# A change to a kernel

A Trainium2 kernel in raw Bass. Each change is traced through the code before it is run; then its result is given, and at the end why.

## The inputs

From the reference program:

~~~python
kernel_name = 'mk_decoder_preln_d1_seqx_r2_2b562a'
~~~

The reference program's inputs, by name, type and shape:

~~~text
x: float32 [2, 2048, 512]
ctx_1024: float32 [2, 128, 512]
mask_SxS2_bk0: bool [2048, 128]
L0_attn_w_fc: float32 [512, 512]
L0_attn_w_proj: float32 [512, 512]
L0_attn_ln_g: float32 [512]
L0_attn_ln_b: float32 [512]
L0_xattn_Wq: float32 [512, 1024]
L0_xattn_Wk: float32 [512, 1024]
L0_xattn_Wv: float32 [512, 1024]
L0_xattn_Wo: float32 [1024, 512]
L0_ffn_gate_w: float32 [512, 32]
L0_ffn_shared_gate_w: float32 [512, 1024]
L0_ffn_shared_up_w: float32 [512, 1024]
L0_ffn_shared_down_w: float32 [1024, 512]
L0_ffn_routed_gate_w: float32 [32, 512, 1024]
L0_ffn_routed_up_w: float32 [32, 512, 1024]
L0_ffn_routed_down_w: float32 [32, 1024, 512]
~~~

## The kernel

This version passes the check below. Parts that the changes do not touch are left out, as marked.

~~~python
from contextlib import ExitStack
import concourse.bass as bass
from concourse import mybir
TOK, C, P = 4096, 512, 128
NB = 2
KC = C // P
TILES = TOK // P
GT = 4
GTOK = GT * P
GROUPS = TOK // GTOK
EPS = 1e-5
class Link:
# ... lines 13 to 19 left out
    link(nc.vector.tensor_single_scalar(t.bitcast(I32), v.bitcast(I32), 1, op=ALU.logical_shift_right))
    link(nc.vector.tensor_scalar(y.bitcast(I32), t.bitcast(I32), -1.0, float(0x5F3759DF), ALU.mult, ALU.add))
    for _ in range(4):
        link(nc.vector.scalar_tensor_tensor(out=t, in0=y, scalar=-0.5, in1=y, op0=ALU.mult, op1=ALU.mult))
        link(nc.vector.tensor_tensor(t, t, v, ALU.mult))
        link(nc.vector.scalar_tensor_tensor(out=y, in0=t, scalar=1.5, in1=y, op0=ALU.add, op1=ALU.mult))
def split_matmuls(nc, out, a, b, first, last):
    nc.tensor.matmul(out, a[0], b[0], start=first, stop=False)
    nc.tensor.matmul(out, a[0], b[1], start=False, stop=False)
    return nc.tensor.matmul(out, a[1], b[0], start=False, stop=last)
def self_attention(nc, ident, stats, x, w_fc, w_proj, ln_g, ln_b, x1, mybir, bass, ExitStack):
    F32, F32R, I32 = mybir.dt.float32, mybir.dt.float32r, mybir.dt.int32
    ALU, ACT = mybir.AluOpType, mybir.ActivationFunctionType
    NH = C // P
    S = C * C // P
    SC = S // P
    NPAIR = SC // 2
    STEPS = NH * NPAIR
    LAG = 3
    RING = 4
    x_t = x.rearrange("(t p) c -> p t c", p=P)
    x1_t = x1.rearrange("(t p) c -> p t c", p=P)
    with ExitStack() as ctx:
        sb = lambda n, s, d=F32: ctx.enter_context(nc.sbuf_tensor("a_" + n, s, d))
        ps = lambda n, s: ctx.enter_context(nc.psum_tensor("a_" + n, s, F32))
        sem = lambda n: ctx.enter_context(nc.semaphore("a_" + n))
        kH, kL = (sb(n, [P, SC, P], F32R) for n in ("kH", "kL"))
        vH, vL = (sb(n, [P, SC, P], F32R) for n in ("vH", "vL"))
        qH, qL = (sb(n, [P, 2, NH, GTOK], F32R) for n in ("qH", "qL"))
# ... lines 49 to 53 left out
        var, var1, var2, r1, r2, up, off, scale, shift = (sb(n, [P, GT]) for n in "v v1 v2 r1 r2 up off scale shift".split())
        r, p = sb("r", [P, 2, 2, GTOK]), sb("p", [P, 2, 2, GTOK])
        pH, pL = (sb(n, [P, RING, 2, GTOK], F32R) for n in ("pH", "pL"))
# ... lines 57 to 59 left out
        pX, pT = ps("pX", [P, GTOK]), ps("pT", [P, GT, P])
# ... lines 61 to 110 left out
        def _(pool):
# ... lines 112 to 115 left out
            def body(g, first, last):
                for j in range(STEPS):
# ... lines 118 to 120 left out
                    nc.gpsimd.tensor_tensor(pL[:, j % RING, :, :], p[:, j % 2, :, :], pH[:, j % RING, :, :].bitcast(F32),
                                            ALU.subtract).then_inc(s["low"], 1)
            groups(pool, body)
        @block.scalar
        def _(act):
# ... lines 126 to 132 left out
            def normalize(G, t):
                if t == 0:
                    act.wait_ge(s["own"], LINKS * (G + 1))
                    if not (isinstance(G, int) and G == 0):
                        act.wait_ge(s["xt"], NH * G)
                scaled(qn[:, t, :], G, t, scale, shift).then_inc(s["normed"], 1)
            def add_base(G, t):
                if t == 0 and not (isinstance(G, int) and G < 2):
                    act.wait_ge(s["o1"], NH * (G - 1))
                scaled(base[:, bass.ds(G % 2, 1), t, :].rearrange("p o c -> p (o c)"), G, t, up, off).then_inc(s["based"], 1)
            def q_high(G, h):
                act.wait_ge(s["qt"], G * NH + h + 1)
                high(qH[:, bass.ds(G % 2, 1), h, :].rearrange("p o c -> p (o c)"), pX[:, :]).then_inc(s["qH"], 1)
# ... lines 146 to 158 left out
            def body(g, first, last):
                for j in range(STEPS):
                    n = STEPS * g + j
                    h, c = divmod(j, NPAIR)
                    act.wait_ge(s["score"], n + 1)
# ... lines 164 to 188 left out
        def _(dve):
            v = nc.vector
            def row_stats(G, t):
                if t == 0:
                    dve.wait_ge(s["x_in0"], 16 * (G + 1))
# ... lines 194 to 201 left out
            def both(link, ps, own, op):
                op(ps)
                link(op(own))
# ... lines 205 to 235 left out
            def q_affine(G, h):
                dve.wait_ge(s["xt"], G * NH + h + 1)
                v.tensor_scalar(pX[:, :], pX[:, :], gT[:, h:h + 1], bT[:, h:h + 1], ALU.mult, ALU.add).then_inc(s["qt"], 1)
            def q_low(G, h):
                dve.wait_ge(s["qH"], G * NH + h + 1)
                at = (slice(None), bass.ds(G % 2, 1), h, slice(None))
                v.tensor_tensor(qL[at].rearrange("p o c -> p (o c)"), pX[:, :], qH[at].rearrange("p o c -> p (o c)").bitcast(F32),
                                ALU.subtract).then_inc(s["qL"], 1)
            def split_low(low, high, source, n, made, count):
                dve.wait_ge(made, n + 1)
                at = (slice(None), slice(n * KC, (n + 1) * KC), slice(None))
                v.tensor_tensor(low[at], source.rearrange("p (a c) -> p a c", a=KC), high[at].bitcast(F32), ALU.subtract).then_inc(count, 1)
# ... lines 248 to 259 left out
            def add_out(k, g, h, early):
# ... lines 261 to 264 left out
                v.tensor_tensor(o1[:, h % 2, :, :], pT[:, :, :],
                                base[:, bass.ds(g % 2, 1), :, h * P:(h + 1) * P].rearrange("p o t c -> p (o t) c"),
                                ALU.add).then_inc(s["o1"], 1)
# ... lines 268 to 271 left out
            def body(g, first, last):
                link = None if last else Link(dve, s["own"], LINKS * (g + 1))
                for j in range(STEPS):
# ... lines 275 to 283 left out
                    v.tensor_tensor(p[:, j % 2, :, :], r[:, j % 2, :, :], pS[j % 2][:, :, :], ALU.mult).then_inc(s["p"], 1)
# ... lines 285 to 306 left out
        def _(pe):
            def x_transpose(G, h):
                if h == 0:
                    pe.wait_ge(s["normed"], GT * G + GT)
# ... lines 311 to 314 left out
                m.then_inc(s["xt"], 1)
# ... lines 316 to 319 left out
            pe.wait_ge(s["ident"], 1)
# ... lines 321 to 347 left out
            def body(g, first, last):
                for j in range(STEPS):
# ... lines 350 to 356 left out
                    for i in range(2):
                        m = 2 * c + i
                        at = (slice(None), bass.ds(g % 2, 1), h, slice(None))
                        last_m = split_matmuls(nc, pS[j % 2][:, i, :], (kH[:, m, :], kL[:, m, :]),
                                               tuple(q[at].rearrange("p o c -> p (o c)") for q in (qH, qL)), True, True)
                    last_m.then_inc(s["score"], 1)
# ... lines 363 to 379 left out
def wait(eng, sem, value):
    if not (isinstance(value, int) and value <= 0):
        eng.wait_ge(sem, value)
def split_weights(nc, ctx, tag, parts, mybir):
# ... lines 384 to 391 left out
    def load(sp, start=0, stop=len(parts)):
        for n in range(start, stop):
            src = parts[n][0]
            wait(sp, low_done, n + 1 - SLOTS)
            sp.dma_start(shaped(stage[:, n % SLOTS, :], src), src).then_inc(arrived[n % SLOTS], 16)
    def high(act, start=0, stop=len(parts)):
        for n in range(start, stop):
            src, hi, _ = parts[n]
            act.wait_ge(arrived[n % SLOTS], 16 * (n // SLOTS + 1))
            nc.scalar.activation(hi, shaped(stage[:, n % SLOTS, :], hi), mybir.ActivationFunctionType.Copy).then_inc(high_done, 1)
    def low(dve, start=0, stop=len(parts)):
        for n in range(start, stop):
            src, hi, lo = parts[n]
            dve.wait_ge(high_done, n + 1)
            nc.vector.tensor_tensor(lo, shaped(stage[:, n % SLOTS, :], lo), hi.bitcast(F32),
                                    mybir.AluOpType.subtract).then_inc(low_done, 1)
# ... lines 408 to 416 left out
def cross_attention(nc, ident, stats, x1, ctx_in, mask, Wq, Wk, Wv, Wo, x2, mybir, bass, ExitStack):
    F32, F32R, U8 = mybir.dt.float32, mybir.dt.float32r, mybir.dt.uint8
    ALU, ACT, AX = mybir.AluOpType, mybir.ActivationFunctionType, mybir.AxisListType
    HD = 64
    INNER = Wq.shape[1]
    NPAIR = INNER // P
    KEYS = ctx_in.shape[1]
    SCALE = HD ** -0.5
# ... lines 425 to 428 left out
    HALF = SUB // 2
    x1_t = x1.rearrange("(t p) c -> p t c", p=P)
    x2_t = x2.rearrange("(t p) c -> p t c", p=P)
    with ExitStack() as keep:
# ... lines 433 to 438 left out
        with ExitStack() as ctx:
            sb = lambda n, s, d=F32: ctx.enter_context(nc.sbuf_tensor("b_" + n, s, d))
            ps = lambda n, s: ctx.enter_context(nc.psum_tensor("b_" + n, s, F32))
# ... lines 442 to 476 left out
            def _(act):
# ... lines 478 to 483 left out
                for j in range(NPAIR):
# ... lines 485 to 489 left out
                    wait(act, s[f"k_out{j % 2}"], 32 * (j // 2))
# ... lines 491 to 500 left out
            def _(dve):
# ... lines 502 to 506 left out
                for j in range(NPAIR):
# ... lines 508 to 512 left out
                    wait(dve, s[f"k_out{j % 2}"], 32 * (j // 2))
                    sub(k1[1][:, j % 2, :], pK[j % 2][:, 1, :], k1[0][:, j % 2, :]).then_inc(s["kL"], 1)
                dve.wait_ge(s["zero"], 4)
                for n in range(2 * NB):
# ... lines 517 to 519 left out
                    for i in range(2):
                        at = (slice(None), b, slice(half * NPAIR // 2, (half + 1) * NPAIR // 2), i, slice(i * HD, (i + 1) * HD))
# ... lines 522 to 524 left out
            def _(pe):
# ... lines 526 to 533 left out
                for j in range(NPAIR):
                    wait(pe, s["kL"], j - 1)
                    for a in range(KC):
                        at = (slice(None), a, slice(j * P, (j + 1) * P))
# ... lines 538 to 540 left out
                for n in range(2 * NB):
                    wait(pe, s["vL"], n - 1)
                    b, half = divmod(n, 2)
                    for a in range(KC):
                        at = (slice(None), a, slice(half * INNER // 2, (half + 1) * INNER // 2))
                        m = split_matmuls(nc, pV[n % 2][:, :, :, :].rearrange("p a i d -> p (a i d)"), (cH[:, a, b, :], cL[:, a, b, :]),
                                          (wvH[at], wvL[at]), a == 0, a == KC - 1)
                    m.then_inc(s["v_ps"], 1)
        with ExitStack() as ctx:
            sb = lambda n, s, d=F32: ctx.enter_context(nc.sbuf_tensor("b_" + n, s, d))
            ps = lambda n, s: ctx.enter_context(nc.psum_tensor("b_" + n, s, F32))
# ... lines 552 to 556 left out
            xH, xL = (sb(n, [P, KC, GTOK], F32R) for n in ("xH", "xL"))
            qH, qL = (sb(n, [P, 2, GTOK], F32R) for n in ("qH", "qL"))
            S = sb("S", [P, 2, SUB, KEYS])
            nm, rs, ri = (sb(n, [P, 2, SUB]) for n in ("nm", "rs", "ri"))
            tH, tL = (sb(n, [KEYS, 2, GTOK], F32R) for n in ("tH", "tL"))
            aH, aL = (sb(n, [P, NPAIR, GTOK], F32R) for n in ("aH", "aL"))
            pQ, pS = ps("pQ", [P, GTOK]), ps("pS", [P, GT, 2, KEYS])
            pT, pO = ps("pT", [KEYS, 2, GTOK]), ps("pO", [P, GTOK])
            pY = [ps(f"pY{i}", [P, C])[:, :] for i in range(2)]
            pX = [y.rearrange("p (a c) -> p a c", c=P) for y in pY]
            s = {n: ctx.enter_context(nc.semaphore("b_" + n)) for n in
                 ("m_in own k_in x_in0 x_in1 r_in0 r_in1 bias normed xt xH xL q_ps qH qL score masked nmax exp rinv prob"
# ... lines 569 to 578 left out
            def _(sp):
# ... lines 580 to 601 left out
                for i in range(GT):
                    wait(sp, s["normed"], i - 1)
                    load(i, i)
                def body(g, b, pb, first, last):
                    if b > pb:
                        sp.wait_ge(s["score"], NPAIR * g)
                        for part, dst in zip(later, (kH, kL)):
                            for i in range(2):
                                row = slice(i * HD, (i + 1) * HD)
# ... lines 611 to 613 left out
                    if not last:
                        for i in range(GT):
                            sp.wait_ge(s["normed"], g * GT + GT + i - 1)
# ... lines 617 to 620 left out
            def _(pool):
                def body(g, b, pb, first, last):
                    for j in range(NPAIR):
                        n = NPAIR * g + j
                        for half in range(2):
                            at = (slice(None), j % 2, slice(half * HALF, (half + 1) * HALF))
                            pool.wait_ge(s["rinv"], 2 * n + half + 1)
                            nc.gpsimd.tensor_tensor(S[at], S[at], ri[at].unsqueeze(2).to_broadcast([P, HALF, KEYS]), ALU.mult).then_inc(s["prob"], 1)
                groups(pool, body)
            @block.scalar
            def _(act):
# ... lines 632 to 641 stand in the diff
                        e = nc.scalar.activation(S[:, j % 2, i, :], S[:, j % 2, i, :], ACT.Exp,
                                                 bias=nm[:, j % 2, i:i + 1], accum_out=rs[:, j % 2, i:i + 1])
                    e.then_inc(s["exp"], 1)
                def t_high(m):
                    act.wait_ge(s["tp"], m + 1)
                    wait(act, s["pv"], m)
                    nc.scalar.activation(tH[:, :, :], pT[:, :, :], ACT.Copy).then_inc(s["tH"], 1)
                def a_high(m, g, j):
                    act.wait_ge(s["pv"], m + 1)
                    wait(act, s["wo"], GT * g)
# ... lines 652 to 670 stand in the diff
                        exps(n, j, 1)
                groups(act, body)
                n = NPAIR * GROUPS
                a_high(n - 2, GROUPS - 1, NPAIR - 2)
                t_high(n - 1)
                a_high(n - 1, GROUPS - 1, NPAIR - 1)
            @block.vector
            def _(dve):
                sub = lambda out, in_, hi: nc.vector.tensor_tensor(out, in_, hi.bitcast(F32), ALU.subtract)
                def norm(g, i):
                    t = g * GT + i
                    at = bass.ds(t, 1)
                    dve.wait_ge(s[f"x_in{i % 2}"], 16 * (g * (GT // 2) + i // 2 + 1))
                    wait(dve, s["xt"], t - 1)
                    nc.vector.tensor_scalar(xn[:, i % 2, :], xb[:, i % 2, :], mv[:, at, 0], rstd[:, at],
                                            ALU.subtract, ALU.mult).then_inc(s["normed"], 1)
                def x_low(t, i):
# ... lines 688 to 694 stand in the diff
                def add_mask(m, g, j):
                    dve.wait_ge(s["score"], m + 1)
                    wait(dve, s["tp"], m - 1)
                    if j == 0:
                        nc.vector.tensor_scalar(bias[:, :, :], mu[:, bass.ds((g % BG) * GT, GT), :],
                                                -1.0, FMAX, ALU.add, ALU.mult).then_inc(s["bias"], 1)
                        dve.wait_ge(s["bias"], g + 1)
                    nc.vector.tensor_tensor(S[:, j % 2, :, :].rearrange("p (t i) k -> p t i k", i=2), pS[:, :, :, :],
                                            bias[:, :, :].unsqueeze(2).to_broadcast([P, GT, 2, KEYS]),
                                            ALU.add).then_inc(s["masked"], 1)
                def maximum(m, j):
                    dve.wait_ge(s["masked"], m + 1)
                    nc.vector.tensor_reduce(nm[:, j % 2, :], S[:, j % 2, :, :], axis=AX.X, op=ALU.max, negate=True).then_inc(s["nmax"], 1)
                def inverse(m, j, half):
                    at = (slice(None), j % 2, slice(half * HALF, (half + 1) * HALF))
                    dve.wait_ge(s["exp"], 2 * m + half + 1)
                    nc.vector.reciprocal(ri[at], rs[at]).then_inc(s["rinv"], 1)
# ... lines 712 to 717 left out
                def add(g, i):
# ... lines 719 to 721 left out
                    nc.vector.tensor_tensor(xr[:, i % 2, :], pY[i % 2], xr[:, i % 2, :], ALU.add).then_inc(s["res"], 1)
# ... lines 723 to 726 left out
                def outputs(g):
                    for i in range(GT):
                        add(g, i)
                        if i:
                            out_stats(g, i - 1)
                    out_stats(g, GT - 1)
                layernorm_stats(nc, Link(dve, s["own"]), stats, KC, mv, var, tmp, rstd, mybir)
                dve.wait_ge(s["m_in"], 16)
                norm(0, 0)
                norm(0, 1)
                for i in range(GT):
# ... lines 738 to 744 stand in the diff
                        add_mask(n, g, j)
                        if j or not first:
# ... lines 747 to 763 stand in the diff
                            for i in {NPAIR - 5: (0, 1), NPAIR - 3: (2, 3)}.get(j, ()):
                                norm(g + 1, i)
                groups(dve, body)
                n = NPAIR * GROUPS
                inverse(n - 1, NPAIR - 1, 1)
                a_low(n - 2, NPAIR - 2)
# ... lines 770 to 773 left out
            def _(pe):
                def x_transpose(t, i, g):
                    pe.wait_ge(s["normed"], t + 1)
                    if i < 2:
                        wait(pe, s["res"], GT * (g - 1))
                    else:
                        pe.wait_ge(s["xL"], t - 1)
                    for a in range(KC):
                        m = nc.tensor.transpose(pX[i % 2][:, a, :], xn[:, i % 2, a * P:(a + 1) * P], ident[:, :])
                    m.then_inc(s["xt"], 1)
                def query(m, j):
                    wait(pe, s["qL"], m)
                    for a in range(KC):
                        at = (slice(None), a, slice(j * P, (j + 1) * P))
                        last = split_matmuls(nc, pQ[:, :], (wqH[at], wqL[at]), (xH[:, a, :], xL[:, a, :]), a == 0, a == KC - 1)
                    last.then_inc(s["q_ps"], 1)
                def scores(m, j):
                    pe.wait_ge(s["qL"], m + 1)
                    wait(pe, s["masked"], m)
                    for t in range(GT):
                        q_at = (slice(None), j % 2, slice(t * P, (t + 1) * P))
                        last = split_matmuls(nc, pS[:, t, :, :], (qH[q_at], qL[q_at]), (kH[:, j, :, :], kL[:, j, :, :]), True, True)
                    last.then_inc(s["score"], 1)
                def p_transpose(m, j):
                    wait(pe, s["tL"], m)
                    for t in range(GT):
                        if t % (GT // 2) == 0:
                            pe.wait_ge(s["prob"], 2 * m + t // (GT // 2) + 1)
                        for i in range(2):
                            last = nc.tensor.transpose(pT[:, i, t * P:(t + 1) * P], S[:, j % 2, 2 * t + i, :], ident[:, :])
                    last.then_inc(s["tp"], 1)
                def values(m, b, j):
                    pe.wait_ge(s["tL"], m + 1)
                    wait(pe, s["aL"], m)
                    for i in range(2):
                        last = split_matmuls(nc, pO[:, :], (vH[:, b, j, i, :], vL[:, b, j, i, :]), (tH[:, i, :], tL[:, i, :]), i == 0, i == 1)
                    last.then_inc(s["pv"], 1)
                def project(g, i):
# ... lines 812 to 815 left out
                    for j in range(NPAIR):
                        if j == NPAIR - 1:
                            pe.wait_ge(s["aL"], NPAIR * g + NPAIR)
                        at = (slice(None), j, slice(i * P, (i + 1) * P))
                        last = split_matmuls(nc, pY[i % 2], (aH[at], aL[at]), (woH[:, j, :], woL[:, j, :]), j == 0, j == NPAIR - 1)
# ... lines 821 to 823 left out
                pe.wait_ge(s["xL"], GT)
                query(0, 0)
                def body(g, b, pb, first, last):
                    if b > pb:
                        pe.wait_ge(s["k_in"], 64 * b)
                    for j in range(NPAIR):
# ... lines 830 to 843 left out
                        if j == NPAIR - 1 and not last:
                            pe.wait_ge(s["xL"], turn + GT)
# ... lines 846 to 859 left out
def shared_experts(nc, ident, stats, x2, gate_w, Wg, Wu, Wd, onehot, xs, base_out, mybir, bass, ExitStack):
    F32, F32R = mybir.dt.float32, mybir.dt.float32r
    ALU, ACT, AX = mybir.AluOpType, mybir.ActivationFunctionType, mybir.AxisListType
    EXP = gate_w.shape[1]
    IC = Wg.shape[1] // P
    x2_t, xs_t, out_t = (a.rearrange("(t p) c -> p t c", p=P) for a in (x2, xs, base_out))
    with ExitStack() as ctx:
        sb = lambda n, s, d=F32: ctx.enter_context(nc.sbuf_tensor("c_" + n, s, d))
# ... lines 868 to 874 stand in the diff
        xr, o3, xo = sb("xr", [P, 2, C]), sb("o3", [P, 2, C]), sb("xo", [P, GT, C])
        xH, xL = (sb(n, [P, KC, GTOK], F32R) for n in ("xH", "xL"))
        sg, h = sb("sg", [P, 2, GTOK]), sb("h", [P, 2, GTOK])
        hH, hL = (sb(n, [P, IC, GTOK], F32R) for n in ("hH", "hL"))
        top, score, first_of = sb("top", [P, GT]), sb("score", [P, GT]), sb("first_of", [P, GT])
        rank = sb("rank", [P, GT, EXP])
# ... lines 881 to 892 stand in the diff
            parts += [(w_v[:, a, :], hi[:, a, :], lo[:, a, :]) for a in range(KC)]
        wd_v = Wd.rearrange("(a p) n -> p a n", p=P)
        parts += [(wd_v[:, a:a + 2, :], wdH[:, a:a + 2, :], wdL[:, a:a + 2, :]) for a in range(0, IC, 2)]
        load_parts, high_parts, low_parts, low_done = split_weights(nc, ctx, "c_", parts, mybir)
        def groups(eng, body):
            body(0, True, False)
# ... lines 899 to 904 left out
        def _(sp):
            def load(t, i):
                sp.dma_start(xb[:, i % 2, :], row(x2_t, t)).then_inc(s[f"x_in{i % 2}"], 16)
            sp.dma_start(rw[:, :, :], gate_w.rearrange("(a p) n -> p a n", p=P)).then_inc(s["g_in"], 16)
# ... lines 909 to 911 left out
            for i in range(2, GT):
                sp.wait_ge(s["normed"], i - 1)
                load(i, i)
            load_parts(sp, KC)
            def body(g, first, last):
                sp.wait_ge(s["xs"], g + 1)
                sp.dma_start(xs_t[:, bass.ds(g * GT, GT), :], xo[:, :, :]).then_inc(s["xs_out"], 16)
                for i in range(GT):
                    t = g * GT + i
                    if not last:
                        sp.wait_ge(s["normed"], t + GT - 1)
                        load(t + GT, i)
                    wait(sp, s["sum"], t - 1)
# ... lines 925 to 932 left out
            sp.wait_ge(s["xs_out"], 16 * GROUPS)
            for i in range(2):
                sp.wait_ge(s[f"out{i}"], 16 * TILES // 2)
        @block.gpsimd
        def _(pool):
            nc.gpsimd.iota(ramp[:, :], pattern=[[-1, EXP]], base=EXP, channel_multiplier=0).then_inc(s["ramp"], 1)
        @block.scalar
        def _(act):
            def x_high(t, i):
# ... lines 942 to 948 stand in the diff
            high_parts(act, KC, 2 * KC)
            def body(g, first, last):
                for i in range(IC):
                    n = IC * g + i
# ... lines 953 to 965 stand in the diff
                    for i in range(GT):
                        x_high(GT * g + GT + i, i)
            groups(act, body)
        @block.vector
        def _(dve):
            sub = lambda out, in_, hi: nc.vector.tensor_tensor(out, in_, hi.bitcast(F32), ALU.subtract)
            def norm(g, i):
                t = g * GT + i
                at = bass.ds(t, 1)
                dve.wait_ge(s[f"x_in{i % 2}"], 16 * (g * (GT // 2) + i // 2 + 1))
                nc.vector.tensor_scalar(x3[:, i, :], xb[:, i % 2, :], mv[:, at, 0], rstd[:, at],
                                        ALU.subtract, ALU.mult).then_inc(s["normed"], 1)
            def x_low(t, i):
                dve.wait_ge(s["xH"], t + 1)
                at = (slice(None), slice(None), slice(i * P, (i + 1) * P))
                sub(xL[at], pX[:, :, :], xH[at]).then_inc(s["xL"], 1)
            def route(g):
                link = Link(dve, s["own"], SL + RL * g)
# ... lines 984 to 992 stand in the diff
                assert link.n == RL
            def scale(g):
                dve.wait_ge(s["score"], g + 1)
                if not (isinstance(g, int) and g == 0):
                    dve.wait_ge(s["xs_out"], 16 * g)
                for i in range(GT):
                    m = nc.vector.tensor_scalar(xo[:, i, :], x3[:, i, :], score[:, i:i + 1], None, ALU.mult)
                m.then_inc(s["xs"], 1)
# ... lines 1001 to 1007 stand in the diff
            norm(0, 0)
            norm(0, 1)
            low_parts(dve, 0, KC)
            for i in range(GT):
                x_low(i, i)
                if i + 2 < GT:
                    norm(0, i + 2)
            low_parts(dve, KC, 2 * KC)
            def body(g, first, last):
                for i in range(IC):
                    n = IC * g + i
                    dve.wait_ge(s["sig"], n + 1)
                    nc.vector.tensor_tensor(sg[:, i % 2, :], sg[:, i % 2, :], pG[i % 2][:, :], ALU.mult).then_inc(s["gated"], 1)
                    dve.wait_ge(s["gated"], n + 1)
# ... lines 1022 to 1030 stand in the diff
                    if first:
                        low_parts(dve, 2 * KC + i // 2, 2 * KC + (i + 1) // 2)
                    if i == IC - 3 and not last:
                        dve.wait_ge(s["xs"], g + 1)
                        norm(g + 1, 0)
                for i in range(GT):
                    if not last:
# ... lines 1038 to 1043 left out
                    wait(dve, s[f"out{i % 2}"], 16 * (g * (GT // 2) + i // 2))
                    nc.vector.tensor_tensor(o3[:, i % 2, :], pD[i % 2][:, :], xr[:, i % 2, :], ALU.add).then_inc(s["sum"], 1)
            groups(dve, body)
        @block.tensor
        def _(pe):
            def x_transpose(t, i):
                pe.wait_ge(s["normed"], t + 1)
                wait(pe, s["xL"], t)
                for a in range(KC):
                    m = nc.tensor.transpose(pX[:, a, :], x3[:, i, a * P:(a + 1) * P], ident[:, :])
                m.then_inc(s["xt"], 1)
            for i in range(GT):
                x_transpose(i, i)
            def hidden(out, wH, wL, i, count):
                for a in range(KC):
                    at = (slice(None), a, slice(i * P, (i + 1) * P))
# ... lines 1060 to 1070 stand in the diff
                if first:
                    pe.wait_ge(s["rL"], 1)
                    pe.wait_ge(low_done, KC)
                for i in range(IC):
                    n = IC * g + i
                    wait(pe, s["h"], n - 1)
# ... lines 1077 to 1085 stand in the diff
                        x_transpose(t + GT, i)
                    if first and i == 0:
                        pe.wait_ge(low_done, len(parts))
                    wait(pe, s["sum"], t - 1)
                    for c in range(IC):
                        if i == 0:
                            pe.wait_ge(s["hL"], IC * g + c + 1)
                        at = (slice(None), c, slice(i * P, (i + 1) * P))
                        m = split_matmuls(nc, pD[i % 2][:, :], (hH[at], hL[at]), (wdH[:, c, :], wdL[:, c, :]), c == 0, c == IC - 1)
                    m.then_inc(s["down"], 1)
            groups(pe, body)
def routing_tables(nc, onehot, index, table, weights, mybir, ExitStack):
    F32, BF, I32 = mybir.dt.float32, mybir.dt.bfloat16, mybir.dt.int32
    ALU, AX = mybir.AluOpType, mybir.AxisListType
    EXP = onehot.shape[2]
    NSLOT, NIDX = table.shape[2], index.shape[1]
    with ExitStack() as ctx:
        sb = lambda n, s, d=F32: ctx.enter_context(nc.sbuf_tensor("r_" + n, s, d))
        ps = lambda n, s: ctx.enter_context(nc.psum_tensor("r_" + n, s, F32))
        tri, ones = sb("tri", [P, P], BF), sb("ones", [P, P], BF)
        rampi, lanei = sb("rampi", [P, P], I32), sb("lanei", [P, 1], I32)
        ramp, lane, thr = sb("ramp", [P, P]), sb("lane", [P, 1]), sb("thr", [P, EXP - 1])
        A, B = sb("A", [P, TILES, EXP]), sb("B", [P, TILES, EXP])
        cmp_n, cmp_s = sb("cmp_n", [P, EXP, EXP - 1]), sb("cmp_s", [P, NSLOT + 1, EXP])
        n_e, ea, eb, st128 = sb("n_e", [P, EXP]), sb("ea", [P, EXP]), sb("eb", [P, EXP]), sb("st128", [P, EXP])
# ... lines 1111 to 1114 left out
        pR, pT = ps("pR", [P, 2, TILES // 2, EXP]), ps("pT", [P, 2, TILES // 2, EXP])
        pI = ps("pI", [P, 3, NIDX])
        s = {n: ctx.enter_context(nc.semaphore("r_" + n)) for n in "ones tri rampi own counted placed indexed".split()}
# ... lines 1118 to 1135 left out
        def _(pe):
            pe.wait_ge(s["tri"], 1)
            half = TILES // 2
            for i in range(2):
                nc.tensor.matmul(pR[:, i, :, :], tri[:, :], onehot[:, i * half:(i + 1) * half, :], start=True, stop=True)
# ... lines 1141 to 1148 left out
        def _(dve):
            v = nc.vector
            link = Link(dve, s["own"])
            flat = lambda a: a.rearrange("p i t e -> p (i t) e")
            dve.wait_ge(s["rampi"], 2)
            link(v.tensor_copy(ramp[:, :], rampi[:, :]))
            link(v.tensor_copy(lane[:, :], lanei[:, :]))
            link(v.tensor_scalar(thr[:, :], ramp[:, 1:EXP], float(P), None, ALU.mult))
            dve.wait_ge(s["counted"], 1)
            link(v.tensor_copy(A[:, :, :], flat(pT[:, :, :, :])))
            def running(a, b, n, axis_len):
                d = 1
                while d < axis_len:
                    v.tensor_copy(b[:, 0:d], a[:, 0:d])
                    link(v.tensor_tensor(b[:, d:], a[:, d:], a[:, 0:axis_len - d], ALU.add))
# ... lines 1164 to 1166 left out
            link(v.tensor_tensor(cmp_n[:, :, :], incl[:, TILES - 1, :].unsqueeze(2).to_broadcast([P, EXP, EXP - 1]),
                                 thr[:, :].unsqueeze(1).to_broadcast([P, EXP, EXP - 1]), ALU.is_gt))
            link(v.tensor_reduce(n_e[:, :], cmp_n[:, :, :], axis=AX.X, op=ALU.add))
# ... lines 1170 to 1191 left out
            v.tensor_copy(idx_f[:, :], ramp[:, 0:NIDX]).then_inc(s["placed"], 1)
# ... lines 1193 to 1215 left out
        sb = lambda n, d: ctx.enter_context(nc.sbuf_tensor("e_" + n, [P, self.pieces, 2, self.half], d))
# ... lines 1217 to 1242 left out
def routed_experts(nc, ident, xs, base, weights, index, table, out, mybir, bass, ExitStack):
    F32, F32R, I32 = mybir.dt.float32, mybir.dt.float32r, mybir.dt.int32
    ALU, ACT = mybir.AluOpType, mybir.ActivationFunctionType
    EXP, _, IW = weights.Wg.shape
    IC = IW // P
    HALF = weights.half
# ... lines 1249 to 1254 left out
    with ExitStack() as ctx:
        sb = lambda n, s, d=F32: ctx.enter_context(nc.sbuf_tensor("d_" + n, s, d))
        ps = lambda n, s: ctx.enter_context(nc.psum_tensor("d_" + n, s, F32))
        xg, bg, og = sb("xg", [P, C]), sb("bg", [P, C]), sb("og", [P, C])
        ix, ib, iw = (sb(n, [P, 1], I32) for n in ("ix", "ib", "iw"))
        xH, xL = (sb(n, [P, KC, P], F32R) for n in ("xH", "xL"))
        first = sb("first", [1, 1])
        sg, h = sb("sg", [P, 2, HALF]), sb("h", [P, 2, HALF])
        hH, hL = (sb(n, [P, IC, P], F32R) for n in ("hH", "hL"))
# ... lines 1264 to 1266 left out
        pX, pD = ps("pX", [P, KC, P]), ps("pD", [P, C])
# ... lines 1268 to 1290 left out
        def _(pool):
# ... lines 1292 to 1313 left out
            pool.wait_ge(s["xt"], 1)
            gather_x(1, s["ix"], 1, s["x_in"])
            def body(t, e, split):
                pool.wait_ge(s["x_in"], 16 * t + 16)
                pool.wait_ge(s["xt"], t + 2)
# ... lines 1319 to 1333 left out
        def _(act):
            def x_high(t):
                act.wait_ge(s["xt"], t + 1)
                nc.scalar.copy(xH[:, :, :], pX[:, :, :]).then_inc(s["xH"], 1)
            x_high(0)
            nc.scalar.activation(first[:, :], ident[0:1, 0:1], ACT.Silu)
            def body(t, e, split):
# ... lines 1341 to 1348 left out
                def h_high(n):
                    act.wait_ge(s["ht"], 2 * t + n + 1)
                    nc.scalar.copy(hH[:, 4 * n:4 * n + 4, :], pT[n][:, :, :]).then_inc(s["hH"], 1)
# ... lines 1352 to 1363 left out
        def _(dve):
            sub = lambda out, in_, hi: nc.vector.tensor_tensor(out, in_, hi.bitcast(F32), ALU.subtract)
            def x_low(t):
                dve.wait_ge(s["xH"], t + 1)
                sub(xL[:, :, :], pX[:, :, :], xH[:, :, :]).then_inc(s["xL"], 1)
# ... lines 1369 to 1376 left out
            def body(t, e, split):
# ... lines 1378 to 1382 left out
                def gate(n):
                    dve.wait_ge(s["silu"], 2 * t + n + 1)
                    dve.wait_ge(s["h"], 2 * t + 2)
                    nc.vector.tensor_tensor(h[:, n, :], sg[:, n, :], pU[n][:, :], ALU.mult).then_inc(s["h"], 1)
                def h_low(n):
                    dve.wait_ge(s["hH"], 2 * t + n + 1)
                    sub(hL[:, 4 * n:4 * n + 4, :], pT[n][:, :, :], hH[:, 4 * n:4 * n + 4, :]).then_inc(s["hL"], 1)
# ... lines 1390 to 1403 left out
                nc.vector.tensor_tensor(og[:, :], pD[:, :], bg[:, :], ALU.add).then_inc(s["sum"], 1)
# ... lines 1405 to 1407 left out
        def _(pe):
            def x_transpose(arrived, count):
# ... lines 1410 to 1412 left out
                m.then_inc(s["xt"], 1)
# ... lines 1414 to 1422 left out
            pe.wait_ge(s["xL"], 1)
            pe.wait_ge(s["h"], 2)
            gate_up(0, 0, AHEAD)
            def body(t, e, split):
# ... lines 1427 to 1431 left out
                def down(n):
                    wait_low(pe, e, n)
                    pe.wait_ge(s["hL"], 2 * t + (n - GU) // (DN // 2) + 1)
# ... lines 1435 to 1447 left out
                pe.wait_ge(s["xL"], t + 2)
# ... lines 1449 to 1452 left out
def decoder_layer(nc, x, ctx_in, mask, w_fc, w_proj, ln_g, ln_b, Wq, Wk, Wv, Wo, gate_w, sg_w, su_w, sd_w, rg_w, ru_w, rd_w, out):
    F32 = mybir.dt.float32
    x1, x2, xs, base = (nc.dram_tensor(n, (TOK, C), F32, kind="Internal").ap() for n in ("x1", "x2", "xs", "base"))
    slots = 2 * (TOK // P)
    experts = gate_w.shape[1]
    with ExitStack() as ctx:
        ident = ctx.enter_context(nc.sbuf_tensor("ident", [P, P], F32))
# ... lines 1460 to 1462 left out
        onehot = ctx.enter_context(nc.sbuf_tensor("onehot", [P, TILES, experts], mybir.dt.bfloat16))
# ... lines 1464 to 1488 left out
~~~

## The check

Each version is built for the chip and then run in the instruction-level simulator with its race detector on. The run must end, and the outputs must be finite and agree with the reference within bounds. A version can fail by a data race, a semaphore race, a deadlock, NaN or inf, wrong values, a read of memory that it has not written, or a refusal by the build. The simulator fills memory that was never written with NaN and refuses most reads of bytes that still belong to an earlier tile.

## Change 1, to the kernel above

~~~diff
--- before.py
+++ after.py
@@ -632,10 +632,6 @@
                 def x_high(t, i):
                     act.wait_ge(s["xt"], t + 1)
                     nc.scalar.activation(xH[:, :, i * P:(i + 1) * P], pX[i % 2], ACT.Copy).then_inc(s["xH"], 1)
-                def q_high(m, j):
-                    act.wait_ge(s["q_ps"], m + 1)
-                    wait(act, s["score"], m - 1)
-                    nc.scalar.activation(qH[:, j % 2, :], pQ[:, :], ACT.Copy, scale=SCALE).then_inc(s["qH"], 1)
                 def exps(m, j, half):
                     act.wait_ge(s["nmax"], m + 1)
                     for i in range(half * HALF, (half + 1) * HALF):
@@ -652,19 +648,16 @@
                     nc.scalar.activation(aH[:, j, :], pO[:, :], ACT.Copy).then_inc(s["aH"], 1)
                 for i in range(GT):
                     x_high(i, i)
-                q_high(0, 0)
                 def body(g, b, pb, first, last):
                     for j in range(NPAIR):
                         n = NPAIR * g + j
-                        if j < NPAIR - 1:
-                            q_high(n + 1, j + 1)
                         if not last:
+                            if j == NPAIR - 2:
+                                act.wait_ge(s["q_ps"], NPAIR * g + NPAIR)
                             for i in {NPAIR - 2: (0, 1), NPAIR - 1: (2, 3)}.get(j, ()):
                                 x_high(GT * g + GT + i, i)
                         if j > 1 or not first:
                             a_high(n - 2, g if j > 1 else g - 1, (j - 2) % NPAIR)
-                        if j == NPAIR - 1 and not last:
-                            q_high(n + 1, 0)
                         exps(n, j, 0)
                         if j or not first:
                             t_high(n - 1)
@@ -688,7 +681,10 @@
                     dve.wait_ge(s["xH"], t + 1)
                     at = (slice(None), slice(None), slice(i * P, (i + 1) * P))
                     sub(xL[at], pX[i % 2], xH[at]).then_inc(s["xL"], 1)
-                def q_low(m, j):
+                def q_split(m, j):
+                    dve.wait_ge(s["q_ps"], m + 1)
+                    wait(dve, s["score"], m - 1)
+                    nc.vector.tensor_scalar(qH[:, j % 2, :], pQ[:, :], SCALE, None, ALU.mult).then_inc(s["qH"], 1)
                     dve.wait_ge(s["qH"], m + 1)
                     nc.vector.scalar_tensor_tensor(out=qL[:, j % 2, :], in0=pQ[:, :], scalar=SCALE, in1=qH[:, j % 2, :].bitcast(F32),
                                                    op0=ALU.mult, op1=ALU.subtract).then_inc(s["qL"], 1)
@@ -738,7 +734,7 @@
                     x_low(i, i)
                     if i + 2 < GT:
                         norm(0, i + 2)
-                q_low(0, 0)
+                q_split(0, 0)
                 def body(g, b, pb, first, last):
                     for j in range(NPAIR):
                         n = NPAIR * g + j
@@ -747,17 +743,17 @@
                             inverse(n - 1, (j - 1) % NPAIR, 1)
                         maximum(n, j)
                         if j < NPAIR - 1:
-                            q_low(n + 1, j + 1)
+                            q_split(n + 1, j + 1)
                         if not last:
                             for i in {NPAIR - 2: (0, 1), NPAIR - 1: (2, 3)}.get(j, ()):
                                 x_low(GT * g + GT + i, i)
                         if j > 1 or not first:
                             a_low(n - 2, (j - 2) % NPAIR)
-                        if j == NPAIR - 1 and not last:
-                            q_low(n + 1, 0)
                         inverse(n, j, 0)
                         if j or not first:
                             t_low(n - 1)
+                        if j == NPAIR - 1 and not last:
+                            q_split(n + 1, 0)
                         if j == 1 and not first:
                             outputs(g - 1)
                         if not last:
@@ -868,7 +864,9 @@
         ps = lambda n, s: ctx.enter_context(nc.psum_tensor("c_" + n, s, F32))
         wgH, wgL, wuH, wuL = (sb(n, [P, KC, IC * P], F32R) for n in ("wgH", "wgL", "wuH", "wuL"))
         wdH, wdL = (sb(n, [P, IC, C], F32R) for n in ("wdH", "wdL"))
-        rw, (rH, rL) = sb("rw", [P, KC, EXP]), (sb(n, [P, KC, EXP], F32R) for n in ("rH", "rL"))
+        rw, rHL = sb("rw", [P, KC, EXP]), sb("rHL", [P, KC, 2, EXP], F32R)
+        rH, rL = rHL[:, :, 0, :], rHL[:, :, 1, :]
+        lt, lg = sb("lt", [2 * EXP, GTOK]), sb("lg", [P, GT, EXP])
         ramp, desc = sb("ramp", [P, EXP], mybir.dt.int32), sb("desc", [P, EXP])
         mv, rstd, var, tmp = sb("mv", [P, TILES, 2]), *(sb(n, [P, TILES]) for n in ("rstd", "var", "tmp"))
         xb, x3 = sb("xb", [P, 2, C]), sb("x3", [P, GT, C])
@@ -881,12 +879,13 @@
         pG = [ps(f"pG{i}", [P, GTOK]) for i in range(2)]
         pU = [ps(f"pU{i}", [P, GTOK]) for i in range(2)]
         pD = [ps(f"pD{i}", [P, C]) for i in range(2)]
-        pX, pR = ps("pX", [P, KC, P]), ps("pR", [P, GT, EXP])
+        pX, pR = ps("pX", [P, KC, P]), ps("pR", [P, GT, 2, EXP])
+        pL = pX[0:2 * EXP, :, :].rearrange("p a c -> p (a c)")
         s = {n: ctx.enter_context(nc.semaphore("c_" + n)) for n in
-             ("ramp g_in rH rL x_in0 x_in1 r_in0 r_in1 normed xt xH xL gate up sig gated h hH hL logit top own score xs xs_out"
+             ("ramp g_in rH rL x_in0 x_in1 r_in0 r_in1 normed xt xH xL gate up sig gated h hH hL logit_ps lt logit top own score xs xs_out"
               " down sum out0 out1").split()}
         SL = 16
-        RL = 4
+        RL = 5
         parts = []
         for w, hi, lo in ((Wg, wgH, wgL), (Wu, wuH, wuL)):
             w_v = w.rearrange("(a p) n -> p a n", p=P)
@@ -942,7 +941,7 @@
                 act.wait_ge(s["xt"], t + 1)
                 nc.scalar.activation(xH[:, :, i * P:(i + 1) * P], pX[:, :, :], ACT.Copy).then_inc(s["xH"], 1)
             act.wait_ge(s["g_in"], 16)
-            nc.scalar.activation(rH[:, :, :], rw[:, :, :], ACT.Copy).then_inc(s["rH"], 1)
+            nc.scalar.activation(rH, rw[:, :, :], ACT.Copy).then_inc(s["rH"], 1)
             high_parts(act, 0, KC)
             for i in range(GT):
                 x_high(i, i)
@@ -953,13 +952,17 @@
                     act.wait_ge(s["gate"], n + 1)
                     wait(act, s["h"], n - 1)
                     nc.scalar.activation(sg[:, i % 2, :], pG[i % 2][:, :], ACT.Sigmoid).then_inc(s["sig"], 1)
-                    if i == 1:
+                    if i == 2:
                         act.wait_ge(s["top"], g + 1)
                         nc.scalar.activation(score[:, :], top[:, :], ACT.Sigmoid).then_inc(s["score"], 1)
                     act.wait_ge(s["h"], n + 1)
                     if i == 0:
                         wait(act, s["down"], GT * g)
                     nc.scalar.activation(hH[:, i, :], h[:, i % 2, :], ACT.Copy).then_inc(s["hH"], 1)
+                    if i == 0:
+                        act.wait_ge(s["logit_ps"], g + 1)
+                        wait(act, s["logit"], g)
+                        nc.scalar.activation(lt[:, :], pL, ACT.Copy).then_inc(s["lt"], 1)
                     if first:
                         high_parts(act, 2 * KC + i // 2, 2 * KC + (i + 1) // 2)
                 if not last:
@@ -984,9 +987,10 @@
                 dve.wait_ge(s["logit"], g + 1)
                 wait(dve, s["score"], g)
                 wide = lambda v: v.unsqueeze(2).to_broadcast([P, GT, EXP])
-                nc.vector.tensor_reduce(top[:, :], pR[:, :, :], axis=AX.X, op=ALU.max).then_inc(s["top"], 1)
+                link(nc.vector.tensor_reduce(lg[:, :, :], pR[:, :, :, :].rearrange("p t i e -> p t e i"), axis=AX.X, op=ALU.add))
+                nc.vector.tensor_reduce(top[:, :], lg[:, :, :], axis=AX.X, op=ALU.max).then_inc(s["top"], 1)
                 dve.wait_ge(s["top"], g + 1)
-                link(nc.vector.tensor_tensor(rank[:, :, :], pR[:, :, :], wide(top[:, :]), ALU.is_equal))
+                link(nc.vector.tensor_tensor(rank[:, :, :], lg[:, :, :], wide(top[:, :]), ALU.is_equal))
                 link(nc.vector.tensor_tensor(rank[:, :, :], rank[:, :, :], desc[:, :].unsqueeze(1).to_broadcast([P, GT, EXP]), ALU.mult))
                 link(nc.vector.tensor_reduce(first_of[:, :], rank[:, :, :], axis=AX.X, op=ALU.max))
                 link(nc.vector.tensor_tensor(onehot[:, bass.ds(g * GT, GT), :], rank[:, :, :], wide(first_of[:, :]), ALU.is_equal))
@@ -1001,7 +1005,7 @@
             dve.wait_ge(s["ramp"], 1)
             nc.vector.tensor_copy(desc[:, :], ramp[:, :])
             dve.wait_ge(s["rH"], 1)
-            nc.vector.tensor_tensor(rL[:, :, :], rw[:, :, :], rH[:, :, :].bitcast(F32), ALU.subtract).then_inc(s["rL"], 1)
+            nc.vector.tensor_tensor(rL, rw[:, :, :], rH.bitcast(F32), ALU.subtract).then_inc(s["rL"], 1)
             link = Link(dve, s["own"])
             layernorm_stats(nc, link, stats, 1, mv, var, tmp, rstd, mybir)
             assert link.n == SL
@@ -1022,9 +1026,9 @@
                     dve.wait_ge(s["up"], n + 1)
                     wait(dve, s["hL"], n - 1)
                     nc.vector.tensor_tensor(h[:, i % 2, :], sg[:, i % 2, :], pU[i % 2][:, :], ALU.mult).then_inc(s["h"], 1)
-                    if i == 0:
+                    if i == 1:
                         route(g)
-                    if i == 2:
+                    if i == 3:
                         scale(g)
                     dve.wait_ge(s["hH"], n + 1)
                     sub(hL[:, i, :], h[:, i % 2, :], hH[:, i, :]).then_inc(s["hL"], 1)
@@ -1060,11 +1064,17 @@
                     m = split_matmuls(nc, out, (wH[at], wL[at]), (xH[:, a, :], xL[:, a, :]), a == 0, a == KC - 1)
                 m.then_inc(count, 1)
             def logits(g):
-                pe.wait_ge(s["own"], SL + RL * g)
+                wait(pe, s["lt"], g)
+                both = lambda a: nc.tensor.matmul(pL, rHL[:, a, :, :].rearrange("p i e -> p (i e)"), xH[:, a, :], start=a == 0, stop=a == KC - 1)
+                for a in range(KC - 1):
+                    both(a)
+                for a in range(KC):
+                    nc.tensor.matmul(pL[0:EXP, :], rH[:, a, :], xL[:, a, :], start=False, stop=False)
+                m = both(KC - 1)
+                m.then_inc(s["logit_ps"], 1)
+            def logit_transposes(g):
                 for t in range(GT):
-                    for a in range(KC):
-                        at = (slice(None), a, slice(t * P, (t + 1) * P))
-                        m = split_matmuls(nc, pR[:, t, :], (xH[at], xL[at]), (rH[:, a, :], rL[:, a, :]), a == 0, a == KC - 1)
+                    m = nc.tensor.transpose(pR[:, t, :, :].rearrange("p i e -> p (i e)"), lt[:, t * P:(t + 1) * P], ident[0:2 * EXP, 0:2 * EXP])
                 m.then_inc(s["logit"], 1)
             def body(g, first, last):
                 pe.wait_ge(s["xL"], GT * g + GT)
@@ -1077,9 +1087,14 @@
                     hidden(pG[i % 2][:, :], wgH, wgL, i, s["gate"])
                     if first and i == 0:
                         pe.wait_ge(low_done, 2 * KC)
+                    if i == 1:
+                        pe.wait_ge(s["lt"], g + 1)
+                        pe.wait_ge(s["own"], SL + RL * g)
                     hidden(pU[i % 2][:, :], wuH, wuL, i, s["up"])
                     if i == 0:
                         logits(g)
+                    if i == 1:
+                        logit_transposes(g)
                 for i in range(GT):
                     t = GT * g + i
                     if not last:
~~~

### Trace

1. Hunks in order.
 - Cross attention, ACT: `q_high` and its three calls go, and a wait on `q_ps` comes in at `j == NPAIR - 2`. Touches `qH`, `pQ`, `xH`.
 - DVE: `q_low` becomes `q_split`, writing `qH` and `qL`. The group-crossing call moves behind `inverse(n, j, 0)` and `t_low(n - 1)`.
 - Shared experts: `rH`, `rL` become views of `rHL`; new `lt` [2*EXP, 512], `lg` [P, GT, EXP]; `pR` doubles; `pL` is a view of `pX`; new semaphores `logit_ps`, `lt`; `RL` 4 to 5.
 - ACT: strided `rH` write, `score` moved to i = 2, `lt` copy at i = 0.
 - DVE: `route` sums into `lg`; `route` and `scale` move to i = 1 and i = 3.
 - PE: `logits` gives a transposed result in `pL`, and `logit_transposes` follows at i = 1.

2. `qH` slot reuse. `q_split(m)` runs `dve.wait_ge(s["q_ps"], m + 1)`, then `wait(dve, s["score"], m - 1)`. For m = 2, slot 0 was last read by `scores(0)`, and score >= 1 covers it. Both halves are now written after that wait. The first write increments `qH`, and `dve.wait_ge(s["qH"], m + 1)` precedes the second read. That wait matters, because the Trainium skill says DRAIN does not make a same-engine read-after-write safe. PE's `scores` waits `qL` m+1, which follows `qH` m+1. Closed.

3. `pQ` reuse. `query(m)` waits `qL >= m`. The increment for m-1 comes from the last DVE read, after the first read's completion was waited on. ACT no longer reads `pQ`, so one bank has PE and DVE in turn. Closed by `wait(pe, s["qL"], m)`.

4. Did the removed `q_high` protect `xH`? Formerly, at j = NPAIR-2, `q_high(n+1)` waited q_ps >= NPAIR*g + NPAIR. The new line `act.wait_ge(s["q_ps"], NPAIR * g + NPAIR)` stands before `x_high` with that same value. For `xL`, `q_split(n+1, NPAIR-1)` on DVE precedes `x_low` and waits the same count. Both are covered.

5. The other thing `q_high(n+1, 0)` held back was ACT's `exps`. `exps` still waits `nmax`. `maximum(n)` follows `inverse(n-1, ., 1)`, which waited exp >= 2n, so `nm` and `rs` slots are free. `t_high` waits `tp` and `pv`; `a_high` waits `pv` and `wo`. None needed the lost wait.

6. Can the moved `q_split(n+1, 0)` form a cycle? It now sits behind `t_low(n-1)`, which needs `tH`, so `tp >= n`, so `p_transpose(n-1)`. That needs `prob` 2n, from `inverse(n-1, ., 1)` at the start of the iteration. Trouble arises only if PE issues `scores(n+1)` before `p_transpose(n-1)`. The body's order there is left out. What stands: `query(0, 0)` comes before the body and no printed `scores` does, and `k_in` is waited at the body's head, so `scores(n)` belongs to iteration n. `add_mask(n+1)` also waits only tp >= n. PE's `query(n+1, 0)` needs `xL` turn+GT, which DVE gives before `inverse(n)`. No cycle follows from the printed lines; a remnant of doubt stays with the omitted order.

7. The DVE operation is legal: one PSUM input, immediate scale, SBUF F32R output. SCALE is 1/8, exact, and the low half subtracts the actual `qH`. Values hold.

8. `rHL`. ACT writes `rH`, increment `rH`; DVE waits, writes `rL`, increment `rL`; PE waits `rL` 1 at `first` before any `logits`. The view `p i e -> p (i e)` on [P, 2, EXP] is contiguous, giving 2*EXP stationary columns, rH first and rL second.

9. `logits`. `both(0)` has start, out `pL` [2*EXP, 512]: rows 0..EXP-1 hold rH·xH, the next EXP rows rL·xH. `both` covers a = 0..2, then four matmuls `rH`·`xL` add into `pL[0:EXP, :]` with start False, then `both(3)`. Does the smaller output damage bits? The skill's PSUM page says a write without first_mm adds where the bit is set; `both(0)` set all 512 columns of the quadrants it touched. Only one start occurs in the bank. All three product terms are present, and each a appears once. Closed.

10. `pL` shares `pX`'s bank. Before `logits(g)`, `pe.wait_ge(s["xL"], GT * g + GT)` shows that the last `x_low` has read `pX`; its own wait on `xH` covers ACT. After it, the next `x_transpose` is in the loop over GT, behind `pe.wait_ge(s["lt"], g + 1)` at i = 1. So ACT's read of `pL` is over before PE writes that bank. No collision.

11. `lt`. Before ACT rewrites it, `wait(act, s["logit"], g)` shows the transposes of g-1 finished. Transposes take [2*EXP, 128] with a 2*EXP square identity to [128, 2*EXP], all fp32. Shapes fit. With GT = 4, `pR` holds 8*EXP fp32 per partition; pG, pU, pD take six banks and pX and pR one each, eight, provided EXP is at most 64.

12. `pR` reuse: own >= SL + RL*g. Links in `route`: lg, is_equal, mult, first_of, onehot, so 5, matching `RL` and the assert. `top` uses its own semaphore. The first reduction views `p t i e -> p t e i` and adds over i; the link waits before `top` reads `lg`. Closed.

13. Progress, group 0. PE: gate 0, up 0, logits, gate 1, then waits lt 1. ACT: sig 0, h >= 1, hH 0, logit_ps 1, lt 1. DVE's h 0 needs sig 0 and up 0 only. PE continues: up 1, transposes. DVE i = 1: h 1, then `route` waits logit 1. ACT i = 1 needs h >= 2, already given, and i = 2 waits gate 3 (gate of i = 2 needs h >= 1) and top 1. DVE i = 3 waits score 1. No ring; in a middle group down >= GT*g is already issued by PE.

14. `scale` at i = 3 versus `if i == IC - 3` waiting `xs`. If IC were 5 this would hang. Parts step by two through IC (`a:a+2`), so IC is even, and the passing order (scale at 2) demanded IC-3 >= 2. So IC >= 6, and at i = 3 `scale` precedes the norm. Closed.

15. `score` is rewritten at i = 2 of g+1, while `scale(g)` read it; DVE's norm waited xs >= g+1 before any `route(g+1)` could give `top`. `top` itself is guarded by `wait(dve, s["score"], g)`. SBUF growth is about 2 KiB plus `lg`; the total cannot be formed, as SLOTS and other lines are left out.

16. Weighing: no fault found. The riskiest new access is `pL` inside `pX`'s bank, closed by `pe.wait_ge(s["lt"], g + 1)` ahead of the next `x_transpose`. Remaining risk: the omitted PE order of step 6 and the unsummed space. The forecast is a pass.

Verdict before the run: it passes the check (chance of passing: 84 in 100).

### Result

The version passed the check. It also gave the right result on a Trainium2 chip.

## Why change 1 passed

A near version failed with a data race:

~~~text
RaceCondition: Single-core race (core 0)
WRITE(b_xH) without proper synchronization with prior op READ(b_xH) which is PE instruction #3771, but this WRITE is only synchronized with PE instructions through #3752.
Prior Instruction I-7649 :  PE Matmult out=[dt.float32@b_pQ_set:[[512, 128], [1, 512]]] in=[dt.float32r@b_xH_set:[[2048, 128], [1, 512]], dt.float32r@b_wqL_set+896:[[4096, 128], [1, 128]]] start_tensor_calc=False stop_tensor_calc=False tile_size=(128, 128) tile_position=(0, 0) 
[cut]
~~~

From that version to this one:

~~~diff
--- before.py
+++ after.py
@@ -653,4 +653,6 @@
                         n = NPAIR * g + j
                         if not last:
+                            if j == NPAIR - 2:
+                                act.wait_ge(s["q_ps"], NPAIR * g + NPAIR)
                             for i in {NPAIR - 2: (0, 1), NPAIR - 1: (2, 3)}.get(j, ()):
                                 x_high(GT * g + GT + i, i)
~~~

The place most easily broken is ACT's overwrite of `xH` for the next group. `x_high` waits only `s["xt"]`, which counts the transposes into `pX`; at `j == NPAIR - 2` it does not cover the group's last `query`, which may still be reading `xH`. Before the change `q_high(n + 1, j + 1)` at `j == NPAIR - 2` ran first on ACT and waited for `q_ps` at NPAIR*g + NPAIR, the group's last query. The change moves that work to DVE, so DVE keeps the guard before `x_low`, but ACT loses it. `act.wait_ge(s["q_ps"], NPAIR * g + NPAIR)` restores it with the same value.

The near version lacks exactly that wait. Its message names WRITE(b_xH) against the read by PE #3771, with PE synchronized only through #3752. The prior matmul writes `b_pQ`, reads `b_xH` at offset 0 and `b_wqL_set+896`. With a row of 4096 = 4 × 1024, NPAIR is 8, and 896 = 7 × 128 is j = 7, a = 0: the last query of a group. Its flags, start and stop both False, fit `a[1], b[0]` at a = 0. That #3752 is a transpose counted by `xt` is likely, not printed.

The deciding rule comes from the message and the code: a write needs a wait that covers the last read on another engine.

The trace in hindsight. The forecast was right. Step 4 decided it: with n + 1 = NPAIR*g + NPAIR - 1, the removed `q_high` waited for `q_ps` NPAIR*g + NPAIR, and the new line waits for the same. Step 16 called `pL` in the bank of `pX` the riskiest new access; the reasoning for it in step 10 holds, but the near run shows that the `xH` wait of step 4 is a proven breaking point. Step 6 rested on the left-out PE order, and step 15 left the SBUF total unsummed; the pass settles both, as there was neither a deadlock nor a refusal, and the chip run gave the right result.

To carry over. When an operation moves from one engine to another, list the waits it made on the old engine and check whether a later write there relied on them. Here the wait for `q_ps` also guarded the overwrite of `xH`.
